# A change to a kernel

A Trainium2 kernel in raw Bass. Each change is traced through the code before it is run; then its result is given, and at the end why.

## The inputs

From the reference program:

~~~python
kernel_name = 'mk_decoder_preln_d4_seqx_r8_1fc3be'
~~~

The reference program's inputs, by name, type and shape:

~~~text
x: float32 [4, 256, 256]
ctx_1024: float32 [4, 256, 128]
fside_BxS2xS2_0: float32 [4, 256, 256]
fside_BxSx2_0: float32 [4, 256, 2]
L0_attn_norm_w: float32 [256]
L0_attn_in_proj_w: float32 [6448, 256]
L0_attn_conv_w: float32 [3072, 4]
L0_attn_conv_b: float32 [3072]
L0_attn_dt_bias: float32 [48]
L0_attn_A_log: float32 [48]
L0_attn_D_param: float32 [48]
L0_attn_inner_norm_w: float32 [3072]
L0_attn_out_proj_w: float32 [256, 3072]
L0_attn_conv_state: float32 [1, 3072, 3]
L0_attn_ssm_state: float32 [1, 48, 128, 64]
L0_xattn_Wq: float32 [128, 128]
L0_xattn_bq: float32 [128]
L0_xattn_Wk: float32 [128, 128]
L0_xattn_bk: float32 [128]
L0_ffn_gate_w: float32 [256, 64]
L0_ffn_gate_proj: float32 [64, 256, 96]
L0_ffn_up_proj: float32 [64, 256, 96]
L0_ffn_down_proj: float32 [64, 96, 256]
L1_attn_Wq: float32 [256, 256]
L1_attn_bq: float32 [256]
L1_attn_Wk: float32 [256, 256]
L1_attn_bk: float32 [256]
L1_attn_Wv: float32 [256, 256]
L1_attn_bv: float32 [256]
L1_attn_Wo: float32 [256, 256]
L1_attn_bo: float32 [256]
L1_xattn_in_proj_w: float32 [256, 128]
L1_xattn_conv_w: float32 [256, 4]
L1_xattn_conv_b: float32 [256]
L1_xattn_x_proj_w: float32 [40, 256]
L1_xattn_dt_proj_w: float32 [256, 8]
L1_xattn_dt_proj_b: float32 [256]
L1_xattn_A_log: float32 [256, 16]
L1_xattn_D: float32 [256]
L1_ffn_weight: float32 [256, 256]
L1_ffn_bias: float32 [256]
L2_attn_Wq: float32 [256, 256]
L2_attn_Wk: float32 [64, 256]
L2_attn_Wv: float32 [64, 256]
L2_attn_Wo: float32 [256, 256]
L2_ffn_w_r: float32 [256]
L2_ffn_b_r: float32 []
L2_ffn_w1: float32 [256, 1024]
L2_ffn_b1: float32 [1024]
L2_ffn_w2: float32 [1024, 256]
L2_ffn_b2: float32 [256]
L3_attn_W_in: float32 [8224, 256]
L3_attn_W_out: float32 [256, 2048]
L3_attn_gamma: float32 [2048]
L3_attn_beta: float32 [2048]
L3_attn_D: float32 [32, 64]
L3_xattn_Wq: float32 [256, 256]
L3_xattn_Wkv: float32 [128, 512]
L3_xattn_Wout: float32 [256, 256]
L3_xattn_bout: float32 [256]
L3_ffn_wg: float32 [256, 8]
L3_ffn_w1: float32 [8, 128, 256]
L3_ffn_w2: float32 [8, 256, 128]
~~~

## The kernel

This version passes the check below. Parts that the changes do not touch are left out, as marked.

~~~python
from contextlib import ExitStack
import numpy as np
import concourse.bass as bass
from concourse import mybir
F32 = mybir.dt.float32
BF16 = mybir.dt.bfloat16
ALU = mybir.AluOpType
ACT = mybir.ActivationFunctionType
AX = mybir.AxisListType.X
P = 128
B = 4
S = 256
D = 256
KT = D // P
ST = S // P
# ... lines 16 to 21 left out
WARM_UP = 56
SEM_BASE = 110
SEM_EARLY, SEM_LATE = 250, 251
class Stage:
    def __init__(self, nc, name):
        self.nc, self.name, self.stack, self.sems = nc, name, ExitStack(), []
# ... lines 28 to 34 left out
    def sbuf(self, name, shape, dtype=F32):
        return self.stack.enter_context(self.nc.sbuf_tensor(f"{self.name}_{name}", shape, dtype))
    def psum(self, name, shape, dtype=F32):
        return self.stack.enter_context(self.nc.psum_tensor(f"{self.name}_{name}", shape, dtype))
# ... lines 39 to 49 left out
    def link(instruction):
        count[0] += 1
        instruction.then_inc(sem, 1)
        engine.wait_ge(sem, count[0])
        return instruction
# ... lines 55 to 61 left out
    res, xn, xT = g["res"], g["xn"], g["xT"]
# ... lines 63 to 70 left out
        v_chain, var_ready, a_chain, rstd_ready, xn_ready, transposed, copied, added = st.sem(
            "v_chain", "var_ready", "a_chain", "rstd_ready", "xn_ready", "transposed", "copied", "added")
# ... lines 73 to 156 left out
def mamba2(nc, g):
    res, xT, ident, identb, maskT = g["res"], g["xT"], g["ident"], g["identb"], g["maskT"]
    I = g["in"]
    with Stage(nc, "l0w") as wst:
        w_in = wst.sbuf("w_in", [P, KT, 2 * L0_I + 2 * L0_N + L0_H])
        w_out = wst.sbuf("w_out", [P, L0_J, D])
        h0 = wst.sbuf("h0", [P, L0_I])
        chan = wst.sbuf("chan", [P, L0_J, 10])
        heads = wst.sbuf("heads", [L0_H, 2])
# ... lines 166 to 171 left out
        with Stage(nc, "l0p") as st:
            exp_done = st.sem("exp_done")
# ... lines 174 to 187 left out
def mamba2_turn(nc, g, b, late, w_in, w_out, h0, chan, heads, neg_a, rowsL, rowsR):
    res, xT, ident, identb, maskT = g["res"], g["xT"], g["ident"], g["identb"], g["maskT"]
# ... lines 190 to 192 left out
    with Stage(nc, "l0") as out_st:
# ... lines 194 to 199 left out
        with Stage(nc, "l0a") as st:
# ... lines 201 to 212 left out
            with st.block() as block:
# ... lines 214 to 328 left out
                def _(sp):
                    sp.wait_ge(split_done, 1)
                    for q in range(L0_G):
                        for n in range(3):
                            at = 32 * q + n
                            of = slice(q, L0_H, L0_G)
# ... lines 335 to 337 left out
        with Stage(nc, "l0b") as st:
# ... lines 339 to 346 left out
            diff_done, exp_done, g_done, h_done, x_done, y_done, y_out, sq_done, summed = st.sem(
# ... lines 348 to 492 left out
def res4(res):
    return res[:, :, :].rearrange("p (b t) d -> p b t d", b=B)
def warm_up(nc, out, identb, maskT, n=WARM_UP):
    for _ in range(n):
        nc.tensor.matmul(out, identb[:, :], maskT[:, :], start=True, stop=True)
def split_rows(nc, link, c, r1, r2, parts, done):
# ... lines 499 to 505 left out
    nc.vector.tensor_scalar(parts[5], parts[2], -1.0, None, ALU.mult).then_inc(done, 1)
def row3(rows, h, groups, n=3):
    at = 32 * (h % groups)
    return rows[at:at + n, h // groups, :]
def log_decays(nc, outs, rowsL, rowsR, heads, groups, identb, maskT, last_rows=()):
# ... lines 511 to 518 left out
        last = nc.tensor.matmul(out.rearrange("p (n c) -> p n c", c=P)[:, 0:3:2, :], identb[:, :],
                                maskT[:, None, :].broadcast_to([P, 2, P]), start=False, stop=True)
    return last
def context_mix(nc, g):
    res, xT, I = g["res"], g["xT"], g["in"]
    with Stage(nc, "l0xw") as wst:
# ... lines 525 to 527 left out
        with Stage(nc, "l0x") as st:
# ... lines 529 to 533 left out
            pE = st.psum("pE", [P, 2, KT, S])
            pT = st.psum("pT", [P, 2, KT, S])
            po = st.psum("po", [P, 2, ST, S])
            proj, qk_done, energy, max_done, att_done, v_chain, scaled, transp, attT_done, mixed, added = st.sem(
                "proj", "qk_done", "energy", "max_done", "att_done", "v_chain", "scaled", "transp", "attT_done",
                "mixed", "added")
            with st.block() as block:
                @block.tensor
                def _(pe):
                    for b in range(B + 1):
                        if b < B:
# ... lines 545 to 549 left out
                            last.then_inc(proj, 1)
# ... lines 551 to 557 left out
                        if b >= 1:
# ... lines 559 to 568 left out
                            if i >= 2:
                                pe.wait_ge(added, i - 1)
# ... lines 571 to 576 left out
                def _(act):
                    for b in range(B + 1):
                        if b < B:
                            act.wait_ge(proj, b + 1)
# ... lines 581 to 586 left out
                        if b >= 1:
# ... lines 588 to 590 left out
                            nc.scalar.copy(attT[:, (b - 1) % 2, :, :], pT[:, (b - 1) % 2, :, :]).then_inc(attT_done, 1)
# ... lines 592 to 600 left out
                def _(dve):
                    link = in_order(dve, v_chain)
                    for b in range(B + 1):
                        if b < B:
                            dve.wait_ge(energy, b + 1)
                            nc.vector.tensor_reduce(small[:, b % 2, 0, :], pE[:, b % 2, :, :], AX, ALU.max,
                                                    negate=True).then_inc(max_done, 1)
# ... lines 608 to 612 left out
                        if b >= 1:
                            dve.wait_ge(mixed, b)
                            now = res4(res)[:, b - 1, :, :]
                            nc.vector.tensor_tensor(now, now, po[:, (b - 1) % 2, :, :], ALU.add).then_inc(added, 1)
MOE_E, MOE_K, MOE_F, MOE_UNROLL, MOE_RING = 64, 8, 96, 32, 6
MOE_BIG = 2.0 ** 63
def mixture(nc, g):
    res, xT, I = g["res"], g["xT"], g["in"]
    TOK = B * S
    with Stage(nc, "moe") as wst:
# ... lines 623 to 626 left out
        with Stage(nc, "moer") as st:
# ... lines 628 to 633 left out
            loaded, logits, v_chain, shifted, exp_done = st.sem("loaded", "logits", "v_chain", "shifted", "exp_done")
            with st.block() as block:
# ... lines 636 to 647 left out
                def _(act):
                    nc.scalar.copy(xb[:, :, :], xT[:, :, :, :].rearrange("p k b s -> p k (b s)"))
                    act.wait_ge(shifted, 1)
                    nc.scalar.activation(prob[:, :, :], rest[:, :, :], ACT.Exp).then_inc(exp_done, 1)
# ... lines 652 to 655 left out
                def _(dve):
# ... lines 657 to 663 left out
                    dve.wait_ge(exp_done, 1)
# ... lines 665 to 680 left out
        with nc.Fori(0, MOE_E // MOE_UNROLL) as turn, Stage(nc, "moee") as st:
            R, U = MOE_RING, MOE_UNROLL
            LAG = 3
# ... lines 684 to 696 left out
            ex = st.sbuf("ex", [MOE_F, 4, TOK], BF16)
# ... lines 698 to 704 left out
            (cast, wt_ready, g_done, u_done, g_read, u_read, exp_done, one_plus, ln_done, inv_done, gated, h_done,
             o_done, o_act, o_dve, used) = st.sem(
                "cast", "wt_ready", "g_done", "u_done", "g_read", "u_read", "exp_done", "one_plus", "ln_done",
                "inv_done", "gated", "h_done", "o_done", "o_act", "o_dve", "used")
            with st.block() as block:
# ... lines 710 to 764 left out
                def _(act):
                    nc.scalar.preload_act_table_set(EXP_LN)
                    for e in range(U + LAG):
                        if e < U:
# ... lines 769 to 774 left out
                            nc.scalar.activation(ex[:, e % 4, :], gb[:, e % 4, :], ACT.Exp,
                                                 scale=-1.0).then_inc(exp_done, 1)
                        if e >= LAG:
                            i = e - LAG
                            act.wait_ge(o_done, i + 1)
                            if i >= 2:
                                act.wait_ge(used, i - 1)
# ... lines 782 to 784 left out
                        if 1 <= e <= U:
# ... lines 786 to 789 left out
                            nc.scalar.activation(lx[:, i % 2, :], ex[:, i % 4, :], ACT.Ln).then_inc(ln_done, 1)
                            act.wait_ge(ln_done, i + 1)
                            nc.scalar.activation(ex[:, i % 4, :], lx[:, i % 2, :], ACT.Exp,
                                                 scale=-1.0).then_inc(inv_done, 1)
                @block.vector
                def _(dve):
                    dve.wait_ge(wt_ready, 1)
                    for e in range(U + LAG):
                        if e < U:
# ... lines 799 to 803 left out
                            dve.wait_ge(exp_done, e + 1)
                            nc.vector.tensor_scalar(ex[:, e % 4, :], ex[:, e % 4, :], 1.0, MOE_BIG, ALU.add,
                                                    ALU.min).then_inc(one_plus, 1)
                        if e >= LAG:
# ... lines 808 to 812 left out
                            for t in range(NT):
# ... lines 814 to 817 left out
                                if i >= 1 and t == 0:
                                    dve.wait_ge(used, i)
# ... lines 820 to 822 left out
                            last.then_inc(used, 1)
# ... lines 824 to 837 left out
TOK = B * S
HALF = TOK // 2
PAIRS = ((0, 0), (0, 1), (1, 0), (1, 1), (0, 2), (2, 0))
def split3(nc, link, c, r, parts):
    link(nc.vector.tensor_copy(parts[0], c))
    link(nc.vector.tensor_tensor(r, c, parts[0], ALU.subtract))
    link(nc.vector.tensor_copy(parts[1], r))
    link(nc.vector.tensor_tensor(r, r, parts[1], ALU.subtract))
    return nc.vector.tensor_copy(parts[2], r)
def project_heads(nc, g, name, items, v, tables=None):
    units = [(item, half) for item in items for half in range(2)]
    vw, vb, vsrc, vaug = v
    heads, hd = vaug.shape[2], vaug.shape[3] - 1
    with Stage(nc, name) as st:
# ... lines 852 to 854 left out
        parts = st.sbuf("parts", [P, 2, 3, HALF], BF16)
# ... lines 856 to 858 left out
        proj, taken, qf_done, split_done, v_chain, v_proj, v_done = st.sem(
# ... lines 860 to 863 left out
        with st.block() as block:
            @block.tensor
            def _(pe):
                for u, ((w, ws, bias, src, out), half) in enumerate(units):
# ... lines 868 to 870 left out
                    for weight, ps in ((w, pm), (ws, pw)):
# ... lines 872 to 874 left out
                        for k in range(kts):
                            last = nc.tensor.matmul(ps[0:weight.shape[2], u % 2, :], weight[:, k, :],
                                                    srcs(src, k, cols), start=(k == 0), stop=(k == kts - 1))
                    last.then_inc(proj, 1)
                for t in range(NT):
                    if t >= 2:
                        pe.wait_ge(v_done, t - 1)
                    kts = vw.shape[1]
                    for k in range(kts):
                        last = nc.tensor.matmul(pv[:, t % 2, 0:heads * hd], srcs(vsrc, k, slice(t * P, (t + 1) * P)),
# ... lines 885 to 887 left out
            def _(act):
                if tables is None:
                    for u, ((w, ws, bias, src, out), half) in enumerate(units):
                        width = w.shape[2]
                        act.wait_ge(proj, u + 1)
                        if u >= 2:
                            act.wait_ge(split_done, u - 1)
                        nc.scalar.activation(qf[0:width, u % 2, :], pm[0:width, u % 2, :], ACT.Identity,
                                             bias=0.0 if bias is None else bias).then_inc(taken, 1)
                if vb is None:
                    for t in range(NT):
                        act.wait_ge(v_proj, t + 1)
                        nc.scalar.copy(vaug[:, t, :, 0:hd], pv[:, t % 2, 0:heads * hd].rearrange(
# ... lines 901 to 905 left out
            def _(dve):
                link = in_order(dve, v_chain)
                for u, ((w, ws, bias, src, out), half) in enumerate(units):
                    width = w.shape[2]
                    now = qf[0:width, u % 2, :]
                    if tables is not None:
                        dve.wait_ge(proj, u + 1)
                        def table(a):
                            if a.shape[1] == S:
                                return a[0:width, None, :].broadcast_to([width, HALF // S, S])
                            return a[0:width, half * HALF:(half + 1) * HALF].rearrange("p (b s) -> p b s", s=S)
                        def by_s(a):
                            return a.rearrange("p (b s) -> p b s", s=S)
                        link(nc.vector.tensor_tensor(by_s(t1[0:width, :]), by_s(pm[0:width, u % 2, :]),
                                                     table(tables[0]), ALU.mult))
                        nc.vector.tensor_tensor(by_s(now), by_s(pw[0:width, u % 2, :]),
                                                table(tables[1]), ALU.mult).then_inc(taken, 1)
                        dve.wait_ge(taken, u + 1)
                        link(nc.vector.tensor_tensor(now, now, t1[0:width, :], ALU.add))
                    else:
                        dve.wait_ge(taken, u + 1)
                    if u >= 2:
                        dve.wait_ge(sent[u % 2], 16 * (u // 2))
                    split3(nc, link, now, rest[0:width, :],
                           [parts[0:width, u % 2, n, :] for n in range(3)]).then_inc(split_done, 1)
                if vb is not None:
                    for t in range(NT):
                        dve.wait_ge(v_proj, t + 1)
                        nc.vector.tensor_tensor(
                            vaug[:, t, :, 0:hd], pv[:, t % 2, 0:heads * hd].rearrange("p (h d) -> p h d", d=hd),
                            vb.rearrange("p (h d) -> p h d", d=hd), ALU.add).then_inc(v_done, 1)
            @block.sync
            def _(sp):
                for u, ((w, ws, bias, src, out), half) in enumerate(units):
                    width = w.shape[2]
                    sp.wait_ge(split_done, u + 1)
                    sp.dma_start(out[:, :, half * HALF:(half + 1) * HALF].rearrange("n w t -> w n t"),
                                 parts[0:width, u % 2, :, :]).then_inc(sent[u % 2], 16)
                sp.wait_ge(sent[0], 16 * ((len(units) + 1) // 2))
                sp.wait_ge(sent[1], 16 * (len(units) // 2))
def attend(nc, g, name, H, HD, NKV, causal, scale, qparts, kparts, vaug, w_out, b_out):
    res, ident, identb = g["res"], g["ident"], g["identb"]
    R6 = 6 * HD
    RING = 3
# ... lines 950 to 956 stand in the diff
        vb = st.sbuf("vb", [P, 2, ST, NKV, 32])
        negm = st.sbuf("negm", [P, 2, ST, H])
        mT = st.sbuf("mT", [H, 2, S])
        mrest = st.sbuf("mrest", [H, S])
        mparts = st.sbuf("mparts", [H, 2, 3, S], BF16)
# ... lines 962 to 973 stand in the diff
        (v_in, scored, maxed, m_turned, v_chain, m_split, scored2, exp_done, used, quad_copied, quad_turned,
# ... lines 975 to 982 stand in the diff
                def load_stacks(u, *stacks):
                    if u >= RING:
                        sp.wait_ge(used, (u - RING + 1) * NQ)
                    for c in range(len(PAIRS)):
                        rows = slice(c * HD, (c + 1) * HD)
                        for stack, parts, at, into in stacks:
                            sp.dma_start(stack[rows, u % RING, :, :],
                                         parts[PAIRS[c][at]].rearrange("(h d) (b t) -> b d h t", d=HD, b=B)[u]
                                         ).then_inc(into[u], 16)
                    sp.dma_start(ks[R6:R6 + 3, u % RING, :, :], g["in"]["ones_rows2"][:, 0:NKV, :]
                                 ).then_inc(k_in[u], 16)
# ... lines 994 to 1005 stand in the diff
                for u in range(B):
                    if u >= 2:
                        pool.wait_ge(used, (u - 1) * NQ)
                    nc.gpsimd.tensor_copy(vb[:, u % 2, :, :, 0:HD + 1], vaug[:, u * ST:(u + 1) * ST, :, :]
# ... lines 1010 to 1017 stand in the diff
                        h = 2 * pair + e
                        last = nc.tensor.matmul(pA[:, at % 2, e, 0:keys(t)], qs[0:R6, u % RING, h, t * P:(t + 1) * P],
                                                ks[0:R6, u % RING, h // REP, 0:keys(t)], start=True, stop=not causal)
                        if causal:
# ... lines 1022 to 1041 stand in the diff
                    for k in range(ST):
                        q0 = P if causal and k == 1 else 0
                        for e in range(4):
                            h = 4 * q + e
# ... lines 1046 to 1053 stand in the diff
                    for t in range(ST):
# ... lines 1055 to 1173 stand in the diff
    src = xT[:, :, :, :].rearrange("p k b s -> p k (b s)")
    with Stage(nc, "l1") as st:
        w = st.sbuf("w", [P, KT, 4, D])
        bias = st.sbuf("bias", [P, 2, KT])
        rows = st.sbuf("rows", [P, 2, D])
        vaug = st.sbuf("vaug", [P, NT, H, HD + 1])
        normalize(nc, g, [(w[:, :, :, :], I["l1_w"]), (bias[:, :, :], I["l1_b"]), (rows[:, :, :], I["l1_rows"])])
        parts = g["parts"]
        items = [(w[:, :, n, f * P:(f + 1) * P], None, bias[:, n, f:f + 1], src, parts[n][:, f * P:(f + 1) * P, :])
                 for n in range(2) for f in range(KT)]
        project_heads(nc, g, "l1p", items, (w[:, :, 2, :], rows[:, 0, :], src, vaug))
        attend(nc, g, "l1a", H, HD, H, True, HD ** -0.5, parts[0], parts[1], vaug, w[:, :, 3, :], rows[:, 1, :])
def rotary_attention(nc, g):
    I, xT = g["in"], g["xT"]
    H, HD, NKV = 32, 8, 8
    KD = NKV * HD
    src = xT[:, :, :, :].rearrange("p k b s -> p k (b s)")
    with Stage(nc, "l2") as st:
        w = st.sbuf("w", [P, KT, 3 * D + 3 * KD])
        rope = st.sbuf("rope", [P, 2, S])
        vaug = st.sbuf("vaug", [P, NT, NKV, HD + 1])
        normalize(nc, g, [(w[:, :, :], I["l2_w"]), (rope[:, :, :], I["l2_rope"])])
        parts = g["parts"]
        k0 = 3 * D
        items = [(w[:, :, f * P:(f + 1) * P], w[:, :, D + f * P:D + (f + 1) * P], None, src,
                  parts[0][:, f * P:(f + 1) * P, :]) for f in range(KT)]
        items.append((w[:, :, k0:k0 + KD], w[:, :, k0 + KD:k0 + 2 * KD], None, src, parts[1][:, 0:KD, :]))
        project_heads(nc, g, "l2p", items, (w[:, :, k0 + 2 * KD:k0 + 3 * KD], None, src, vaug),
                      tables=(rope[:, 0, :], rope[:, 1, :]))
        attend(nc, g, "l2a", H, HD, NKV, False, HD ** -0.5, parts[0], parts[1][:, 0:KD, :], vaug,
               w[:, :, 2 * D:3 * D], None)
def positional_cross(nc, g):
    I, xT = g["in"], g["xT"]
    H, HD = 32, 8
    src = xT[:, :, :, :].rearrange("p k b s -> p k (b s)")
    csrc = g["ctxT"][:, :, :].rearrange("p (k b) s -> p k (b s)", k=1)
    with Stage(nc, "l3x") as st:
        w = st.sbuf("w", [P, KT, 3, D])
        wk = st.sbuf("wk", [P, 1, 3, D])
        rows = st.sbuf("rows", [P, D])
        vaug = st.sbuf("vaug", [P, NT, H, HD + 1])
        normalize(nc, g, [(w[:, :, :, :], I["l3x_w"]), (wk[:, :, :, :], I["l3x_wk"]), (rows[:, :], I["l3x_row"])])
        parts = g["parts"]
        with Stage(nc, "l3xr") as rt:
            rope = rt.sbuf("rope", [P, 2, TOK])
            axial_tables(nc, g, rope)
            items = [(w[:, :, 0, f * P:(f + 1) * P], w[:, :, 1, f * P:(f + 1) * P], None, src,
                      parts[0][:, f * P:(f + 1) * P, :]) for f in range(KT)]
            items += [(wk[:, :, 0, f * P:(f + 1) * P], wk[:, :, 1, f * P:(f + 1) * P], None, csrc,
                       parts[1][:, f * P:(f + 1) * P, :]) for f in range(KT)]
            project_heads(nc, g, "l3xp", items, (wk[:, :, 2, :], None, csrc, vaug),
                          tables=(rope[:, 0, :], rope[:, 1, :]))
        attend(nc, g, "l3xa", H, HD, H, False, HD ** -0.5, parts[0], parts[1], vaug, w[:, :, 2, :], rows[:, :])
# ... lines 1227 to 1231 left out
def axial_tables(nc, g, rope):
    I = g["in"]
# ... lines 1234 to 1273 left out
def mamba1(nc, g):
    res, xn, I = g["res"], g["xn"], g["in"]
    with Stage(nc, "m1w") as wst:
# ... lines 1277 to 1283 left out
        with Stage(nc, "m1p") as st:
            exp_done = st.sem("exp_done")
            with st.block() as block:
                @block.scalar
                def _(act):
                    nc.scalar.activation(a[:, :, :], a[:, :, :], ACT.Exp).then_inc(exp_done, 1)
                @block.vector
                def _(dve):
                    dve.wait_ge(exp_done, 1)
# ... lines 1293 to 1297 left out
        with Stage(nc, "m1a") as st:
# ... lines 1299 to 1304 left out
            (proj, zeroed, raw_done, conv_done, v_chain, gate_sig, sig_done, u_done, xd_proj, xd_done, dt_proj, a_chain,
             soft_done, sent) = st.sem("proj", "zeroed", "raw_done", "conv_done", "v_chain", "gate_sig", "sig_done",
                                       "u_done", "xd_proj", "xd_done", "dt_proj", "a_chain", "soft_done", "sent")
            with st.block() as block:
                @block.tensor
                def _(pe):
                    for n in range(M1_ET):
# ... lines 1312 to 1315 left out
                        last.then_inc(proj, 1)
# ... lines 1317 to 1333 left out
                def _(act):
                    for n in range(M1_ET):
                        act.wait_ge(proj, n + 1)
# ... lines 1337 to 1347 left out
                    for n in range(M1_ET):
# ... lines 1349 to 1354 left out
                        nc.scalar.activation(soft[:, 2, n, :], soft[:, 1, n, :], ACT.Exp,
                                             scale=-1.0).then_inc(a_chain, 1)
# ... lines 1357 to 1393 left out
        with Stage(nc, "m1b") as st:
# ... lines 1395 to 1405 left out
            (zeroed, decays, inputs, scanned, hc_done, summed, v_chain, y_done, turned) = st.sem(
                "zeroed", "decays", "inputs", "scanned", "hc_done", "summed", "v_chain", "y_done", "turned")
            units = [(b, n, c) for b in range(B) for n in range(M1_ET) for c in range(NCH)]
            READ_AT, TURN_AT, ADD_AT = 1, 2, 4
            with st.block() as block:
# ... lines 1411 to 1439 left out
                def _(dve):
                    link = in_order(dve, v_chain)
                    def read(b):
                        dve.wait_ge(summed, (b + 1) * U)
                        if b >= 1:
                            dve.wait_ge(turned, b)
# ... lines 1446 to 1451 left out
                    def add(b):
                        dve.wait_ge(turned, b + 1)
                        now = res4(res)[:, b, :, :]
# ... lines 1455 to 1476 left out
                def _(pe):
                    def turn(b):
# ... lines 1479 to 1483 left out
                        last.then_inc(turned, 1)
# ... lines 1485 to 1487 left out
                            last = nc.tensor.matmul(py[:, b % 2, n, :], g["ident"][:, :], hc[:, i % R, q, :],
                                                    start=(c == 0 and q == 0), stop=(c == NCH - 1 and q == CH - 1))
# ... lines 1490 to 1493 left out
def ternary(nc, g):
    res, xT, I = g["res"], g["xT"], g["in"]
    with Stage(nc, "l1fw") as wst:
# ... lines 1497 to 1499 left out
        with Stage(nc, "l1f") as st:
# ... lines 1501 to 1506 left out
            v_chain, q_done, turned, qT_done, outp, added, summed = st.sem(
                "v_chain", "q_done", "turned", "qT_done", "outp", "added", "summed")
            with st.block() as block:
                @block.vector
                def _(dve):
# ... lines 1512 to 1521 left out
                    dve.wait_ge(turned, 1)
                    nc.vector.tensor_copy(qT[:, :, :], pt[:, :, 0:D]).then_inc(qT_done, 1)
                    for t in range(NT):
                        dve.wait_ge(added, t + 1)
                        dve.wait_ge(outp, t + 1)
                        nc.vector.tensor_tensor(res[:, t, :], res[:, t, :], po[:, t % 4, 0:D], ALU.add).then_inc(summed, 1)
                @block.gpsimd
                def _(pool):
                    for t in range(NT):
                        nc.gpsimd.tensor_tensor(res[:, t, :], res[:, t, :], bias[:, :], ALU.add).then_inc(added, 1)
                @block.tensor
                def _(pe):
# ... lines 1534 to 1538 left out
                    last.then_inc(turned, 1)
                    pe.wait_ge(qT_done, 1)
                    for t in range(NT):
# ... lines 1542 to 1546 left out
                        last.then_inc(outp, 1)
# ... lines 1548 to 1550 left out
def half_tokens(nc, g, behind=(), behind_in=None):
    res, xT, I = g["res"], g["xT"], g["in"]
    with Stage(nc, "l2fw") as wst:
# ... lines 1554 to 1559 left out
        before = wst.sbuf("before", [P, ST, S])
# ... lines 1561 to 1563 left out
        with Stage(nc, "l2f") as st:
# ... lines 1565 to 1575 left out
            (scored, score_done, sent, row_in, v_chain, up, h_done, down, taken, out_chain, turned, score_row) = st.sem(
                "scored", "score_done", "sent", "row_in", "v_chain", "up", "h_done", "down",
                "taken", "out_chain", "turned", "score_row")
            with st.block() as block:
# ... lines 1580 to 1586 left out
                def _(pe):
# ... lines 1588 to 1591 left out
                    last.then_inc(scored, 1)
                    for u in range(2 * MOD_FT):
                        f, half = u // 2, u % 2
                        if u == 4:
                            pe.wait_ge(score_done, 1)
                            nc.tensor.transpose(po[0:NT, 0, 0:P], score[:, :], g["ident"][:, :]).then_inc(turned, 1)
# ... lines 1598 to 1614 left out
                def _(act):
                    for to, of in behind:
                        act.dma_start(to, of).then_inc(behind_in, 16)
# ... lines 1618 to 1623 left out
                def _(dve):
# ... lines 1625 to 1631 left out
                    for t in range(NT):
                        now = row[:, (t // ST) * S:(t // ST + 1) * S]
# ... lines 1634 to 1651 left out
def top_experts(nc, g):
    res, xT, I = g["res"], g["xT"], g["in"]
# ... lines 1654 to 1755 left out
def quant_linear(nc, g, name, G, xT, wT, kt, out, table_next, add_to=None):
    O = 256
    GK, G4 = G * kt, G * 4
    with Stage(nc, name) as st:
# ... lines 1760 to 1762 left out
        rows = st.sbuf("rows", [P, 3, G4])
# ... lines 1764 to 1850 left out
                        last = nc.tensor.matmul(pw[:, e, n * P:(n + 1) * P], wbc[:, e, n, :], g["ident"][:, :],
                                                start=True, stop=True)
# ... lines 1853 to 1869 left out
def quant_experts(nc, g):
    res, xT, I = g["res"], g["xT"], g["in"]
    with Stage(nc, "l2xw") as wst:
# ... lines 1873 to 1877 left out
        with nc.Fori(0, B // PAIR) as turn, Stage(nc, "l2xo") as out_st:
# ... lines 1879 to 1881 left out
            with Stage(nc, "l2xs") as st:
                sig = st.sbuf("sig", [P, PAIR * ST, EXP_I])
                pt = st.psum("pt", [P, PAIR, S])
                sig_done, v_chain, a_done, turned = st.sem("sig_done", "v_chain", "a_done", "turned")
# ... lines 1886 to 1915 left out
def mamba3(nc, g, before=None):
    I = g["in"]
    with Stage(nc, "l3w") as wst:
        w_in = wst.sbuf("w_in", [P, KT, 4 * L3_I + L3_H])
        w_out = wst.sbuf("w_out", [P, L3_J, D + 1])
# ... lines 1921 to 1925 left out
        rows = [(rowsL[:, :, :], I["ones_rows"][0:38]), (rowsR[:, :, :], I["ones_rows"][0:38])]
# ... lines 1927 to 1945 left out
    ident, identb, maskT = g["ident"], g["identb"], g["maskT"]
# ... lines 1947 to 1963 left out
        py = st.psum("py", [P, 512])
# ... lines 1965 to 2086 left out
    res, xT = g["res"], g["xT"]
    w_in, w_out, gw, rowsL, rowsR = m["w_in"], m["w_out"], m["gw"], m["rowsL"], m["rowsR"]
    xin, xtok, yz, squares = m["xin"], m["xtok"], m["yz"], m["squares"]
    XC, ZC, BC, CC, AC = L3_COLS
    NQ = L3_I // 512
# ... lines 2092 to 2300 left out
def build(nc, I, out, stages=range(12)):
    ctx = ExitStack()
    g = {"in": I}
    def sbuf(name, shape, dtype=F32):
        return ctx.enter_context(nc.sbuf_tensor(name, shape, dtype))
# ... lines 2306 to 2308 left out
        g["parts"] = [nc.dram_tensor(f"parts_{n}", (3, D, B * S), BF16, kind="Internal").ap() for n in "qk"]
# ... lines 2310 to 2348 left out
def kernel(**inputs):
# ... lines 2350 to 2353 left out
    I = {name: nc.dram_tensor(f"in_{name}", a.shape, mybir.dt.from_np(a.dtype), kind="ExternalInput").ap()
# ... lines 2355 to 2359 left out
~~~

## The check

Each version is built for the chip and then run in the instruction-level simulator with its race detector on. The run must end, and the outputs must be finite and agree with the reference within bounds. A version can fail by a data race, a semaphore race, a deadlock, NaN or inf, wrong values, a read of memory that it has not written, or a refusal by the build. The simulator fills memory that was never written with NaN and refuses most reads of bytes that still belong to an earlier tile.

## Change 1, to the kernel above

~~~diff
--- before.py
+++ after.py
@@ -950,7 +950,10 @@
     REP = H // NKV
     NQ = H // 4
     XR = 8
+    N = B * H
+    LAG = H + 8
     OUT_AT, TURN_AT, NORM_AT = 5, 8, 9
+    MAX_AT, O_AT, PROJ_AT, ADD_AT = 1, H + 6, H + 7, H + 8
     with Stage(nc, name) as st:
         qs = st.sbuf("qs", [R6 + 3, RING, H, S], BF16)
         ks = st.sbuf("ks", [R6 + 3, RING, NKV, S], BF16)
@@ -962,12 +965,13 @@
         ex = st.sbuf("ex", [P, XR, ST, S])
         quad = st.sbuf("quad", [P, 2, S])
         rden = st.sbuf("rden", [P, 2, ST, 4])
-        o = st.sbuf("o", [P, ST, H * HD])
+        o = st.sbuf("o", [P, 2, ST, H * HD])
         oT = st.sbuf("oT", [P, KT, S])
         pA = st.psum("pA", [P, 2, 2, S])
-        pS = st.psum("pS", [P, 3, ST, S])
+        pS = st.psum("pS", [P, 2, ST, S])
         pV = st.psum("pV", [P, 2, 512])
         pX = st.psum("pX", [P, 512])
+        pE = st.psum("pE", [P, 512])
         k_in = st.sem(*[f"k_in{u}" for u in range(B)])
         q_in = st.sem(*[f"q_in{u}" for u in range(B)])
         m_rows = st.sem(*[f"m_rows{u}" for u in range(B)])
@@ -975,8 +979,15 @@
          norm, turned, oT_done, outp, added) = st.sem(
             "v_in", "scored", "maxed", "m_turned", "v_chain", "m_split", "scored2", "exp_done", "used",
             "quad_copied", "quad_turned", "norm", "turned", "oT_done", "outp", "added")
+        STEPS = range(LAG + N + ADD_AT - H + 1)
         def keys(t):
             return P if causal and t == 0 else S
+        def quad_at(j, lag):
+            q = (j - lag) // 4
+            return q if (j - lag) % 4 == 0 and 0 <= q < B * NQ else None
+        def batch_at(j, lag):
+            u = (j - lag) // H
+            return u if (j - lag) % H == 0 and 0 <= u < B else None
         with st.block() as block:
             @block.sync
             def _(sp):
@@ -994,12 +1005,12 @@
                 for u in range(RING):
                     load_stacks(u, (ks, kparts, 1, k_in), *(((qs, qparts, 0, q_in),) if u else ()))
                 for u in range(B):
+                    if u >= RING:
+                        load_stacks(u, (ks, kparts, 1, k_in), (qs, qparts, 0, q_in))
                     sp.wait_ge(m_split, u + 1)
                     for n in range(3):
                         sp.dma_start(qs[R6 + n:R6 + n + 1, u % RING, :, :], mparts[:, u % 2, n, :]
                                      ).then_inc(m_rows[u], 16)
-                    if 1 <= u <= B - RING:
-                        load_stacks(u + RING - 1, (ks, kparts, 1, k_in), (qs, qparts, 0, q_in))
             @block.gpsimd
             def _(pool):
                 nc.gpsimd.memset(vb[:, :, :, :, HD + 1:], 0.0)
@@ -1010,8 +1021,12 @@
                                           ).then_inc(v_in, 1)
             @block.tensor
             def _(pe):
-                def first_scores(u, n):
-                    t, pair, at = n // (H // 2), n % (H // 2), u * H + n
+                def first_scores(at):
+                    u, n = at // H, at % H
+                    t, pair = n // (H // 2), n % (H // 2)
+                    if n == 0:
+                        pe.wait_ge(q_in[u], 16 * 6)
+                        pe.wait_ge(k_in[u], 16 * 7)
                     if at >= 2:
                         pe.wait_ge(maxed, at - 1)
                     for e in range(2):
@@ -1022,20 +1037,24 @@
                             last = nc.tensor.matmul(pA[:, at % 2, e, t * P:(t + 1) * P], identb[:, :],
                                                     g["mask"][:, :], start=False, stop=True)
                     last.then_inc(scored, 1)
-                def shifted_scores(u, h):
-                    at = u * H + h
-                    if at >= 3:
-                        pe.wait_ge(exp_done, at - 2)
+                def shifted_scores(at):
+                    u, h = at // H, at % H
+                    if h == 0:
+                        pe.wait_ge(m_rows[u], 16 * 3)
+                    if at >= 2:
+                        pe.wait_ge(exp_done, at - 1)
                     for k in range(ST):
                         q0 = P if causal and k == 1 else 0
-                        last = nc.tensor.matmul(pS[:, at % 3, k, q0:S], ks[:, u % RING, h // REP, k * P:(k + 1) * P],
+                        last = nc.tensor.matmul(pS[:, at % 2, k, q0:S], ks[:, u % RING, h // REP, k * P:(k + 1) * P],
                                                 qs[:, u % RING, h, q0:S], start=True, stop=not causal)
                         if causal:
-                            last = nc.tensor.matmul(pS[:, at % 3, k, q0:q0 + P], identb[:, :], g["maskT"][:, :],
+                            last = nc.tensor.matmul(pS[:, at % 2, k, q0:q0 + P], identb[:, :], g["maskT"][:, :],
                                                     start=False, stop=True)
                     last.then_inc(scored2, 1)
-                def outputs(u, q):
-                    at = u * NQ + q
+                def outputs(at):
+                    u, q = at // NQ, at % NQ
+                    if q == 0:
+                        pe.wait_ge(v_in, u + 1)
                     pe.wait_ge(exp_done, 4 * (at + 1))
                     if at >= 2:
                         pe.wait_ge(quad_copied, at - 1)
@@ -1046,8 +1065,7 @@
                             last = nc.tensor.matmul(pV[32 * e:32 * (e + 1), at % 2, q0:S], vb[:, u % 2, k, h // REP, :],
                                                     ex[:, (u * H + h) % XR, k, q0:S], start=(k == 0), stop=(k == ST - 1))
                     last.then_inc(used, 1)
-                def turn_quad(u, q):
-                    at = u * NQ + q
+                def turn_quad(at):
                     pe.wait_ge(quad_copied, at + 1)
                     if at >= 1:
                         pe.wait_ge(norm, at)
@@ -1055,119 +1073,121 @@
                         last = nc.tensor.transpose(pX[:, t * P:(t + 1) * P], quad[:, at % 2, t * P:(t + 1) * P],
                                                    ident[:, :])
                     last.then_inc(quad_turned, 1)
-                for u in range(B + 1):
-                    if u < B:
-                        pe.wait_ge(q_in[u], 16 * 6)
-                        pe.wait_ge(k_in[u], 16 * 7)
-                    if u >= 1:
-                        if not causal:
-                            if u >= 2:
-                                pe.wait_ge(exp_done, (u - 1) * H)
-                            warm_up(nc, pS[:, 0, 0, 0:P], identb, g["maskT"])
-                        pe.wait_ge(m_rows[u - 1], 16 * 3)
-                        pe.wait_ge(v_in, u)
-                    for h in range(H + TURN_AT - 3):
-                        if u >= 1 and h < H:
-                            shifted_scores(u - 1, h)
-                        if u < B and h < H:
-                            first_scores(u, h)
-                        if u >= 1 and h >= OUT_AT and h % 4 == OUT_AT % 4 and h < H + OUT_AT - 3:
-                            outputs(u - 1, (h - OUT_AT) // 4)
-                        if u >= 1 and h >= TURN_AT and h % 4 == TURN_AT % 4:
-                            turn_quad(u - 1, (h - TURN_AT) // 4)
-                    if u < B:
-                        pe.wait_ge(maxed, (u + 1) * H)
-                        if u >= 1:
-                            pe.wait_ge(norm, u * NQ)
+                def turn_max(u):
+                    pe.wait_ge(maxed, (u + 1) * H)
+                    if u >= 2:
+                        pe.wait_ge(added, u - 1)
+                    for t in range(ST):
+                        last = nc.tensor.transpose(pE[0:H, t * P:(t + 1) * P], negm[:, u % 2, t, :], ident[:, :])
+                    last.then_inc(m_turned, 1)
+                def turn_o(u):
+                    pe.wait_ge(norm, (u + 1) * NQ)
+                    pe.wait_ge(m_split, min(u + 2, B))
+                    for k in range(KT):
                         for t in range(ST):
-                            last = nc.tensor.transpose(pX[0:H, t * P:(t + 1) * P], negm[:, u % 2, t, :], ident[:, :])
-                        last.then_inc(m_turned, 1)
-                    if u >= 1:
-                        pe.wait_ge(norm, u * NQ)
-                        if u < B:
-                            pe.wait_ge(m_split, u + 1)
+                            last = nc.tensor.transpose(pE[:, k * S + t * P:k * S + (t + 1) * P],
+                                                       o[:, u % 2, t, k * P:(k + 1) * P], ident[:, :])
+                    last.then_inc(turned, 1)
+                def project(u):
+                    pe.wait_ge(oT_done, u + 1)
+                    for t in range(ST):
                         for k in range(KT):
-                            for t in range(ST):
-                                last = nc.tensor.transpose(pX[:, k * S + t * P:k * S + (t + 1) * P],
-                                                           o[:, t, k * P:(k + 1) * P], ident[:, :])
-                        last.then_inc(turned, 1)
-                        pe.wait_ge(oT_done, u)
-                        for t in range(ST):
-                            for k in range(KT):
-                                last = nc.tensor.matmul(pX[:, t * D:(t + 1) * D], oT[:, k, t * P:(t + 1) * P],
-                                                        w_out[:, k, :], start=(k == 0), stop=(k == KT - 1))
-                        last.then_inc(outp, 1)
-                        if u < B:
-                            pe.wait_ge(added, u)
+                            last = nc.tensor.matmul(pE[:, t * D:(t + 1) * D], oT[:, k, t * P:(t + 1) * P],
+                                                    w_out[:, k, :], start=(k == 0), stop=(k == KT - 1))
+                    last.then_inc(outp, 1)
+                for i in STEPS:
+                    j = i - LAG
+                    if 0 <= j < N:
+                        shifted_scores(j)
+                    if i < N:
+                        first_scores(i)
+                    if quad_at(j, OUT_AT) is not None:
+                        outputs(quad_at(j, OUT_AT))
+                    if quad_at(j, TURN_AT) is not None:
+                        turn_quad(quad_at(j, TURN_AT))
+                    if batch_at(i, H + MAX_AT) is not None:
+                        turn_max(batch_at(i, H + MAX_AT))
+                    if batch_at(j, O_AT) is not None:
+                        turn_o(batch_at(j, O_AT))
+                    if batch_at(j, PROJ_AT) is not None:
+                        project(batch_at(j, PROJ_AT))
             @block.scalar
             def _(act):
                 for c, (qa, ka) in enumerate(PAIRS):
                     act.dma_start(qs[c * HD:(c + 1) * HD, 0, :, :],
                                   qparts[qa].rearrange("(h d) (b t) -> b d h t", d=HD, b=B)[0]).then_inc(q_in[0], 16)
-                for u in range(B):
-                    for h in range(H + OUT_AT - 2):
-                        at = u * H + h
-                        if h < H:
-                            act.wait_ge(scored2, at + 1)
-                            if at >= XR and at % 4 == 0:
-                                act.wait_ge(used, (at - XR) // 4 + 1)
-                            if causal:
-                                nc.scalar.activation(ex[:, at % XR, 0, :], pS[:, at % 3, 0, :], ACT.Exp, scale=scale)
-                                nc.scalar.activation(ex[:, at % XR, 1, P:S], pS[:, at % 3, 1, P:S], ACT.Exp,
-                                                     scale=scale).then_inc(exp_done, 1)
-                            else:
-                                nc.scalar.activation(ex[:, at % XR, :, :], pS[:, at % 3, :, :], ACT.Exp,
-                                                     scale=scale).then_inc(exp_done, 1)
-                        if h > OUT_AT and (h - OUT_AT) % 4 == 1:
-                            q = u * NQ + (h - OUT_AT) // 4
-                            act.wait_ge(used, q + 1)
-                            if q >= 2:
-                                act.wait_ge(quad_turned, q - 1)
-                            nc.scalar.copy(quad[:, q % 2, :], pV[:, q % 2, 0:S]).then_inc(quad_copied, 1)
-                    act.wait_ge(turned, u + 1)
-                    nc.scalar.copy(oT[:, :, :], pX[:, :].rearrange("p (k q) -> p k q", k=KT)).then_inc(oT_done, 1)
+                for i in STEPS:
+                    at = i - LAG
+                    if 0 <= at < N:
+                        act.wait_ge(scored2, at + 1)
+                        if at >= XR and at % 4 == 0:
+                            act.wait_ge(used, (at - XR) // 4 + 1)
+                        if causal:
+                            nc.scalar.activation(ex[:, at % XR, 0, :], pS[:, at % 2, 0, :], ACT.Exp, scale=scale)
+                            nc.scalar.activation(ex[:, at % XR, 1, P:S], pS[:, at % 2, 1, P:S], ACT.Exp,
+                                                 scale=scale).then_inc(exp_done, 1)
+                        else:
+                            nc.scalar.activation(ex[:, at % XR, :, :], pS[:, at % 2, :, :], ACT.Exp,
+                                                 scale=scale).then_inc(exp_done, 1)
+                    q = quad_at(at, OUT_AT + 1)
+                    if q is not None:
+                        act.wait_ge(used, q + 1)
+                        if q >= 2:
+                            act.wait_ge(quad_turned, q - 1)
+                        nc.scalar.copy(quad[:, q % 2, :], pV[:, q % 2, 0:S]).then_inc(quad_copied, 1)
+                    u = batch_at(at, O_AT)
+                    if u is not None:
+                        act.wait_ge(turned, u + 1)
+                        if u >= 1:
+                            act.wait_ge(outp, u)
+                        nc.scalar.copy(oT[:, :, :], pE[:, :].rearrange("p (k q) -> p k q", k=KT)).then_inc(oT_done, 1)
             @block.vector
             def _(dve):
                 link = in_order(dve, v_chain)
-                def normalized(u, q):
-                    at = u * NQ + q
+                def maximum(at):
+                    u, n = at // H, at % H
+                    t, pair = n // (H // 2), n % (H // 2)
+                    dve.wait_ge(scored, at + 1)
+                    nc.vector.tensor_reduce(negm[:, u % 2, t, 2 * pair:2 * pair + 2], pA[:, at % 2, :, 0:keys(t)],
+                                            AX, ALU.max, negate=True).then_inc(maxed, 1)
+                def normalized(at):
+                    u, q = at // NQ, at % NQ
                     dve.wait_ge(quad_turned, at + 1)
-                    if q == 0 and u >= 1:
-                        dve.wait_ge(turned, u)
                     heads = pX[:, 0:ST * P].rearrange("p (t h d) -> p t h d", t=ST, h=4)
                     link(nc.vector.reciprocal(rden[:, at % 2, :, :], heads[:, :, :, HD]))
                     for t in range(ST):
                         last = nc.vector.tensor_tensor(
-                            o[:, t, 4 * q * HD:4 * (q + 1) * HD].rearrange("p (h d) -> p h d", h=4),
+                            o[:, u % 2, t, 4 * q * HD:4 * (q + 1) * HD].rearrange("p (h d) -> p h d", h=4),
                             heads[:, t, :, 0:HD], rden[:, at % 2, t, :, None].broadcast_to([P, 4, HD]), ALU.mult)
                     last.then_inc(norm, 1)
-                for u in range(B + 1):
-                    for h in range(H + NORM_AT - 3):
-                        if u < B and h < H:
-                            t, pair, at = h // (H // 2), h % (H // 2), u * H + h
-                            dve.wait_ge(scored, at + 1)
-                            nc.vector.tensor_reduce(negm[:, u % 2, t, 2 * pair:2 * pair + 2], pA[:, at % 2, :, 0:keys(t)],
-                                                    AX, ALU.max, negate=True).then_inc(maxed, 1)
-                        if u >= 1 and h >= NORM_AT and h % 4 == NORM_AT % 4:
-                            normalized(u - 1, (h - NORM_AT) // 4)
-                    if u < B:
-                        dve.wait_ge(m_turned, u + 1)
-                        link(nc.vector.tensor_copy(mT[:, u % 2, :], pX[0:H, 0:S]))
-                        if u >= 2:
-                            dve.wait_ge(m_rows[u - 2], 16 * 3)
-                        split3(nc, link, mT[:, u % 2, :], mrest[:, :], [mparts[:, u % 2, i, :] for i in range(3)]
-                               ).then_inc(m_split, 1)
-                    if u >= 1:
-                        dve.wait_ge(outp, u)
-                        for t in range(ST):
-                            now = res4(res)[:, u - 1, t, :]
-                            proj = pX[:, t * D:(t + 1) * D]
-                            if b_out is None:
-                                last = nc.vector.tensor_tensor(now, now, proj, ALU.add)
-                            else:
-                                link(nc.vector.tensor_tensor(o[:, t, :], b_out[:, :], proj, ALU.add))
-                                last = nc.vector.tensor_tensor(now, now, o[:, t, :], ALU.add)
-                        last.then_inc(added, 1)
+                def split_max(u):
+                    dve.wait_ge(m_turned, u + 1)
+                    link(nc.vector.tensor_copy(mT[:, u % 2, :], pE[0:H, 0:S]))
+                    if u >= 2:
+                        dve.wait_ge(m_rows[u - 2], 16 * 3)
+                    split3(nc, link, mT[:, u % 2, :], mrest[:, :], [mparts[:, u % 2, i, :] for i in range(3)]
+                           ).then_inc(m_split, 1)
+                def residual(u):
+                    dve.wait_ge(outp, u + 1)
+                    for t in range(ST):
+                        now = res4(res)[:, u, t, :]
+                        proj = pE[:, t * D:(t + 1) * D]
+                        if b_out is None:
+                            last = nc.vector.tensor_tensor(now, now, proj, ALU.add)
+                        else:
+                            link(nc.vector.tensor_tensor(o[:, u % 2, t, :], b_out[:, :], proj, ALU.add))
+                            last = nc.vector.tensor_tensor(now, now, o[:, u % 2, t, :], ALU.add)
+                    last.then_inc(added, 1)
+                for i in STEPS:
+                    j = i - LAG
+                    if i < N:
+                        maximum(i)
+                    if quad_at(j, NORM_AT) is not None:
+                        normalized(quad_at(j, NORM_AT))
+                    if batch_at(i, H + MAX_AT) is not None:
+                        split_max(batch_at(i, H + MAX_AT))
+                    if batch_at(j, ADD_AT) is not None:
+                        residual(batch_at(j, ADD_AT))
 def causal_attention(nc, g):
     I, xT = g["in"], g["xT"]
     H, HD = 16, 16
~~~

### Trace

1. The diff, in order.
   - Constants: `N = B * H`, `LAG = H + 8`, and `MAX_AT, O_AT, PROJ_AT, ADD_AT = 1, H + 6, H + 7, H + 8`.
   - Buffers: `o` gains a batch parity slot, `pS` drops from 3 slots to 2, and `pE` is new.
   - Helpers: `STEPS`, `quad_at`, `batch_at`.
   - SP: `load_stacks` for batch 3 moves within the `for u in range(B)` loop.
   - PE: batch loops become one step loop. The waits on `q_in`, `k_in`, `m_rows` and `v_in` move into the functions. `warm_up` goes. `turn_max`, `turn_o` and `project` use `pE`.
   - ACT: one step loop, with a new wait on `outp` before `oT`.
   - DVE: `maximum`, `split_max`, `normalized` and `residual` on the same steps.

2. PSUM space per partition: `pA` 2·2·256·4 = 4096 B, `pS` 4096 B, `pV` 4096 B, `pX` 2048 B, `pE` 2048 B. The total is 16384 B, or 8 banks of 2 KiB, exactly what the Trainium skill's PSUM page gives. `pS` lost one bank and `pE` took it. In SBUF `o` grows by ST·H·HD·4 = 2048 B. The full SBUF total cannot be formed from the printed lines.

3. Do two slots of `pS` suffice? `shifted_scores(at)` waits `exp_done, at - 1` for at >= 2. at=2 needs 1, so exp 0, the previous reader of slot 0, is done. at=63 needs 62, so exp 61 is done. The slot index is `at % 2` in both writer and reader. This holds.

4. Are the users of `pE` ordered? Take H=16 and step i.
   - `turn_max(0)` is at 17 and `turn_max(1)` at 33. The second waits `maxed` 32, whose increment follows the linked `mT` copy of `split_max(0)` on DVE.
   - `turn_o(0)` is at j=22, i=46. It waits `m_split` 2, so DVE has read batch 1's maxima.
   - `project(0)` at 47 waits `oT_done` 1. `residual(0)` at 48 waits `outp` 1.
   - `turn_max(2)` at 49 waits `added` 1.
   - For `turn_o(3)`, `norm` 16 comes from DVE instructions queued after `residual(2)`, and the engine queue is strict FIFO.
   The bank changes hands in order at each of these.

5. Are `o` and `oT` reused too early? `normalized` for batch 2 writes `o[:, 0]` after `residual(0)` in DVE order, and that residual waited `outp` 1, behind `turn_o(0)` on PE. ACT waits `outp, u` before overwriting `oT`, so `project(u-1)` has read it. `negm` slot 0 is rewritten from step 32, after `split_max(0)` waited `m_turned` 1. Each closes.

6. Quads: `outputs(0)` at j=5 needs `exp_done` 4, which j=0..3 supplied. ACT copies quad 0 at j=6, `turn_quad(0)` is at j=8 and `normalized(0)` at j=9. ACT's at=8 needs `used` 1, posted at j=5. Nothing here waits on a later step of its own engine.

7. Loads of the first three batches. The prologue `for u in range(RING)` gives `k_in[0..2]` seven DMAs each (6 pairs plus the ones rows) and `q_in[1..2]` six each. ACT issues the six for `q_in[0]`. PE's waits of 16·6 and 16·7 are met for batches 0, 1 and 2.

8. Batch 3. The SP loop now reads:
   - `if u >= RING: load_stacks(u, ...)`
   - `sp.wait_ge(m_split, u + 1)`
   - three DMAs into `m_rows[u]`.
   With RING=3, trip u=0 waits `m_split` 1, u=1 waits 2, u=2 waits 3, and only then does u=3 call `load_stacks(3)`. The old line called `load_stacks(u + RING - 1)` at u=1, that is batch 3 after `m_split` 2. The load now sits one split later. Does PE need batch 3 before split 2 can happen?

9. PE side at H=16 and step i=48. The body first runs `shifted_scores(24)`, whose rows `m_rows[1]` came after `m_split` 2 from step 33. Then `first_scores(48)` has u=3, n=0, and executes `pe.wait_ge(q_in[3], 16 * 6)`. The only increments of `q_in[3]` are in `load_stacks(3)`, because the ACT DMAs feed `q_in[0]` alone and the prologue stops at 2.

10. What posts `m_split` 3? `split_max(2)` does. It runs on DVE where `batch_at(i, H + MAX_AT)` is 2: i - 17 = 32, so i=49. It waits `m_turned` 3, which comes from `turn_max(2)` on PE, also at i=49. DVE meanwhile waits for `scored` 49 in `maximum(48)`, which `first_scores(48)` would post. PE is at step 48, one step short of `turn_max(2)`. The circle is:
   - PE step 48 waits for `q_in[3]`;
   - SP holds that load behind `m_split` 3;
   - DVE posts it only after `m_turned` 3;
   - PE posts that at step 49.

11. Could another path break the circle? `load_stacks(3)` also waits `used >= 4`. That is posted by `outputs(3)` at j=17, i=41, so it is satisfied and is not the obstacle. SP is in order, so it cannot pass its wait at u=2. No other printed increment of `m_split` exists: `split3(...).then_inc(m_split, 1)` is its only source, once per batch. At H=32 the same holds with step 96 against 97. The circle does not depend on timing, since `q_in[3]` is wanted at i=3H and `turn_max(2)` stands at i=3H+1.

12. Can something be met earlier in the first `attend` (H=16, causal)? Up to step 48, steps 3 to 7 found slots and banks ordered. Pool's batch 2 copy waits `used` 4, so `vb` slot 0 is free. `mparts` slot 0 is rewritten only by `split_max(2)`, never reached. The transposes into `pE[0:H, ...]` take fp32 `negm` with the fp32 `ident`, operands of the same kind as before, and TensorE writes PSUM only.

13. Weighing. The SBUF total stays unproven, a growth of 2 KiB. The stall at step 48 is certain on every schedule, with B=4 and RING=3 fixed in the code. The forecast is that the first `attend` stops with PE waiting on `q_in[3]`, SP on `m_split`, and DVE on `scored`: a deadlock.

Verdict before the run: it deadlocks (chance of passing: 3 in 100).

### Result

The version deadlocked.

~~~text
DeadlockException: Deadlock detected!
simulate(): machine quiescent with 20 timeline(s) still parked — deadlock:
  core 0 I-6170: parked on SemWait { wait: SyncWait { sync_type: semaphore, id: 127, ant_name: Some("l1a_m_split"), wait_mode: sem_ge_imm, wait_value: Some(3), wait_reg: None }, receive_overhead_ns: 0 }
  core 0 I-6199: parked on SemWait { wait: SyncWait { sync_type: semaphore, id: 130, ant_name: Some("l1a_used"), wait_mode: sem_ge_imm, wait_value: Some(8), wait_reg: None }, receive_overhead_ns: 35 }
  core 0 I-6655: parked on SemWait { wait: SyncWait { sync_type: semaphore, id: 117, ant_name: Some("l1a_q_in3"), wait_mode: sem_ge_imm, wait_value: Some(96), wait_reg: None }, receive_overhead_ns: 12 }
  core 0 I-7237: parked on SemWait { wait: SyncWait { sync_type: semaphore, id: 128, ant_name: Some("l1a_scored2"), wait_mode: sem_ge_imm, wait_value: Some(26), wait_reg: None }, receive_overhead_ns: 8 }
  core 0 I-7547: parked on SemWait { wait: SyncWait { sync_type: semaphore, id: 123, ant_name: Some("l1a_scored"), wait_mode: sem_ge_imm, wait_value: Some(49), wait_reg: None }, receive_overhead_ns: 7 }
[cut]
~~~

## Why change 1 failed

Another version passed the same check. Against the failing version:

~~~diff
--- before.py
+++ after.py
@@ -946,7 +946,7 @@
 def attend(nc, g, name, H, HD, NKV, causal, scale, qparts, kparts, vaug, w_out, b_out):
     res, ident, identb = g["res"], g["ident"], g["identb"]
     R6 = 6 * HD
-    RING = 3
+    RING = B if H + NKV <= 40 else 3
     REP = H // NKV
     NQ = H // 4
     XR = 8
@@ -991,26 +991,26 @@
         with st.block() as block:
             @block.sync
             def _(sp):
-                def load_stacks(u, *stacks):
-                    if u >= RING:
-                        sp.wait_ge(used, (u - RING + 1) * NQ)
+                def load_stacks(u, *stacks, part=slice(0, 1), of=1):
                     for c in range(len(PAIRS)):
                         rows = slice(c * HD, (c + 1) * HD)
                         for stack, parts, at, into in stacks:
-                            sp.dma_start(stack[rows, u % RING, :, :],
-                                         parts[PAIRS[c][at]].rearrange("(h d) (b t) -> b d h t", d=HD, b=B)[u]
+                            n = stack.shape[2] // of
+                            heads = slice(part.start * n, part.stop * n)
+                            sp.dma_start(stack[rows, u % RING, heads, :],
+                                         parts[PAIRS[c][at]].rearrange("(h d) (b t) -> b d h t", d=HD, b=B)[u, :, heads, :]
                                          ).then_inc(into[u], 16)
-                    sp.dma_start(ks[R6:R6 + 3, u % RING, :, :], g["in"]["ones_rows2"][:, 0:NKV, :]
-                                 ).then_inc(k_in[u], 16)
                 for u in range(RING):
                     load_stacks(u, (ks, kparts, 1, k_in), *(((qs, qparts, 0, q_in),) if u else ()))
+                    sp.dma_start(ks[R6:R6 + 3, u, :, :], g["in"]["ones_rows2"][:, 0:NKV, :]).then_inc(k_in[u], 16)
                 for u in range(B):
-                    if u >= RING:
-                        load_stacks(u, (ks, kparts, 1, k_in), (qs, qparts, 0, q_in))
                     sp.wait_ge(m_split, u + 1)
                     for n in range(3):
                         sp.dma_start(qs[R6 + n:R6 + n + 1, u % RING, :, :], mparts[:, u % 2, n, :]
                                      ).then_inc(m_rows[u], 16)
+                    if RING < B and u < 2:
+                        sp.wait_ge(used, (u + 1) * NQ // 2)
+                        load_stacks(RING, (ks, kparts, 1, k_in), (qs, qparts, 0, q_in), part=slice(u, u + 1), of=2)
             @block.gpsimd
             def _(pool):
                 nc.gpsimd.memset(vb[:, :, :, :, HD + 1:], 0.0)
@@ -1025,8 +1025,8 @@
                     u, n = at // H, at % H
                     t, pair = n // (H // 2), n % (H // 2)
                     if n == 0:
-                        pe.wait_ge(q_in[u], 16 * 6)
-                        pe.wait_ge(k_in[u], 16 * 7)
+                        pe.wait_ge(q_in[u], 16 * (6 if u < RING else 12))
+                        pe.wait_ge(k_in[u], 16 * (7 if u < RING else 12))
                     if at >= 2:
                         pe.wait_ge(maxed, at - 1)
                     for e in range(2):
~~~

The printed wait cycle is in the first `attend` (`l1a`, H=16, B=4, RING=3). PE at step 48 runs `first_scores(48)`, so u=3, n=0, and executes `pe.wait_ge(q_in[3], 16 * 6)`, the parked wait for 96. Only `load_stacks(3)` posts `q_in[3]`. The changed SP loop reaches it in trip u=3, after trip u=2 has passed `sp.wait_ge(m_split, u + 1)`, the parked wait for 3.

`m_split` 3 comes from `split_max(2)` on DVE, which needs `m_turned` 3 from `turn_max(2)` on PE. Both stand at step 49, since `batch_at(i, H + MAX_AT)` gives i = 17 + 32. DVE is parked earlier still, on `scored` 49, which `first_scores(48)` would post. Before the change, batch 3 was loaded at u=1, behind `m_split` 2 and `used` 4, and not behind `m_split` 3.

In the repair `RING = B if H + NKV <= 40 else 3` gives `l1a` and `l2a` four slots, so batch 3 loads in the prologue. For `l3xa` (32 + 32) the ring stays 3 and the load goes in halves at u=0 and u=1, ahead of `m_split` 3. The new PE counts of 12 match two calls of six. This is a cure.

The rule comes from the code: each engine waits on a semaphore that only a later instruction in the circle posts. A chip would hang too (not run); the Trainium skill's page on debugging hangs lists unsatisfiable semaphore waits as a cause.

The trace in hindsight. The forecast was right. Steps 8 to 10 decided it: the load moved behind `m_split` 3, `q_in[3]` wanted at step 48, `turn_max(2)` at step 49. The message shows the same three waits: 96, 3 and `scored` 49. Its other two also fit the count: `outputs` has run at j = 5, 9, 13, 17, 21, so `used` is 5 and the wait for 8 stays parked, while `scored2` is 25 after `shifted_scores(24)`, one short of 26.

The SBUF total that step 2 left open is settled as far as the build, since the program reached the simulator. The claim in step 11 for H=32, steps 96 and 97, follows from the code but was not run. The trace named no second fault.

To carry over. When batch loops are flattened into one step loop and a prefetch is moved in the DMA queue's order, compare the step at which its data is first awaited with the step that posts every semaphore queued ahead of it, for the first batch beyond the ring.
